# A change to a kernel

A Trainium2 kernel in raw Bass. Each change is traced through the code before it is run; then its result is given, and at the end why.

## The inputs

From the reference program:

~~~python
kernel_name = 'mk_flamingo_gated_d1_seqx_r4_893e5c'
~~~

The reference program's inputs, by name, type and shape:

~~~text
x: float32 [4, 512, 512]
itok_BxS_13_99985: int32 [4, 512]
ctx_2048: float32 [4, 512, 512]
g_xattn: float32 [1]
g_ffn: float32 [1]
L0_ffn_gate_W: float32 [6, 512]
L0_ffn_W1: float32 [6, 512, 352]
L0_ffn_b1: float32 [6, 352]
L0_ffn_W2: float32 [6, 352, 512]
L0_ffn_b2: float32 [6, 512]
~~~

## The kernel

This version passes the check below. Parts that the changes do not touch are left out, as marked.

~~~python
from contextlib import ExitStack
import math
import concourse.bass as bass
from concourse import mybir
FP32 = mybir.dt.float32
FP32R = mybir.dt.float32r
BF16 = mybir.dt.bfloat16
FP16 = mybir.dt.float16
I32 = mybir.dt.int32
U32 = mybir.dt.uint32
U16 = mybir.dt.uint16
ALU = mybir.AluOpType
ACT = mybir.ActivationFunctionType
AX_X = mybir.AxisListType.X
P = 128
EPS = 1e-5
VOCAB = 25000
def at_least(engine, sem, value):
    if not (isinstance(value, int) and value <= 0):
        engine.wait_ge(sem, value)
# ... lines 21 to 26 left out
        self.engine, self.sem, self.counted, self.at = engine, sem, counted, 0
# ... lines 28 to 38 left out
def flamingo_kernel(nc, x, ids, ctx, g_xattn, g_ffn, gate_w, w1, b1, w2, b2, out):
    B, S, D = x.shape
    E = ctx.shape[0]
# ... lines 42 to 44 left out
    KD = D // P
    DS = D + 2
    KF1 = F1 // P
    IDC = N // P
    FIRST_BY_POOL = 3
    FAR = 1024.0
    AFTER_ROWS = E - 1
    WARM = (30, 10, 9, 5)
    TILES = N // P + E - 1
    RING = 7
    AHEAD = 4
    TT = S // P
    EARLY = TT + E - 1
# ... lines 58 to 63 stand in the diff
    MA = F2 - (FC - 1) * P
    MB = P - MA
    LW = F2 - MB - (FC - 1) * P
    TABLES = KD + 2 * FC + 1
    ORDER = (tuple(range(FC)), (0, FC - 1, 1))
    REST = (FC - 1) * P
    W1N = KD * P + KD * REST
    WN = W1N + FC * D
    PARTS = [slice(0, KD * P), slice(KD * P, W1N), slice(W1N, WN)]
    EXPERT_IDS = VOCAB // E
    assert N <= 2048 and AHEAD == E and E + 2 == RING - 1
    assert EARLY < RING + 2 and TILES - 7 > EARLY + 2 and F1 == D and MA % 32 == 0 and FC == 3 and 2 * LW == P and B >= 2
    x_rows = x.rearrange("b s d -> (b s) d")
    x1_rows = nc.dram_tensor("x1_scratch", [N + TILES * P, DS], FP32, kind="Internal").ap()
    with ExitStack() as stack:
        def sb(name, shape, dt=FP32):
            return stack.enter_context(nc.sbuf_tensor(name, shape, dt))
        def sem(name):
            return stack.enter_context(nc.semaphore(name))
        banks = [stack.enter_context(nc.psum_tensor(f"bank{i}", [P, 512], FP32)) for i in range(8)]
        hT_ps, aT_ps, y_ps, z_ps = banks[0:4]
        t_ps, hid_ps, o_ps = banks[0:2], (z_ps, y_ps), banks[4:8]
        weights = (nc.sbuf_base + 31) // 32 * 32
        w_raw = [sb(f"w_raw{s}", [P, WN]) for s in range(2)]
        w_hi = [sb(f"w_hi{s}", [P, WN], FP32R) for s in range(2)]
# ... lines 89 to 94 stand in the diff
        aT_lo = sb("aT_lo", [P, KF1, P], FP32R)
        ident = sb("ident", [P, P])
        neg_ident = sb("neg_ident", [P, P], FP32R)
        ones = sb("ones", [P, P])
        act_last = sb("act_last", [P, S])
        X1B = TT * DS
        CTX = E * KD * F1 * 4
        FIRST = [TT * D * 4, 2 * S * 4, KD * S * 4, KD * S * 4, X1B * 4]
        region = (nc.sbuf_base + 31) // 32 * 32
        sb("region", [P, (2 * CTX + sum(FIRST)) // 4])
        def at(name, shape, dt, offset):
            return nc.alloc_sbuf_tensor_at(name, shape, dt, offset=region + offset)
        ctx_hi = at("ctx_hi", [P, E * KD * F1], FP32R, 0)
        ctx_lo = at("ctx_lo", [P, E * KD * F1], FP32R, CTX)
        raw_ctx = at("raw_ctx", [P, E, KF1, D], FP32, 2 * CTX)
        place = [2 * CTX + sum(FIRST[:i]) for i in range(len(FIRST))]
        h2 = at("h2", [P, TT * D], FP32, place[0])
        act = at("act", [P, 2, S], FP32, place[1])
        h2T_hi0 = at("h2T_hi0", [P, KD * S], FP32R, place[2])
        h2T_lo0 = at("h2T_lo0", [P, KD * S], FP32R, place[3])
        x1_even = at("x1_even", [P, X1B], FP32, place[4])
# ... lines 116 to 123 stand in the diff
            return y_ps if j == 0 else z_ps
        x1_odd = at("x1_odd", [P, X1B], FP32, (2 * KD + FC) * S * 4)
        x1_third = at("x1_third", [P, X1B], FP32, CTX + (2 * KD + FC) * S * 4)
        words = at("words", [P, TT, 2, D], U16, place[2])
        words_T = at("words_T", [P, TT, 2 * KD, P], U16, place[3])
        joined = [at(f"joined{i}", [P, KD * S], FP32, CTX + i * KD * S * 4) for i in range(2)]
        def x1_of(b, start, size):
            return (x1_even, x1_odd, x1_third)[b % 3][:, start:start + size]
        def by_dma(b):
            return 1 < b < B
        def mix_bank(b):
            return t_ps[1] if b else o_ps[0]
# ... lines 136 to 149 left out
        gw_rows = nc.alloc_sbuf_tensor_at("gw_rows", [NE, D], FP32, offset=w_lo1 + 2 * KD * P * 4)
        b1_rows = nc.alloc_sbuf_tensor_at("b1_rows", [NE, 4 * P], FP32, offset=w_lo1 + 2 * KD * P * 4 + D * 4)
        tables = sb("tables", [P, TABLES * NE])
        gwT = tables[:, 0:KD * NE].rearrange("p (k e) -> p k e", e=NE)
        b2_rows = sb("b2_rows", [P, D])
# ... lines 155 to 159 left out
        x_ring = sb("x_ring", [P, RING * DS])
        used = [IDC * 2 * TILES // 2]
        def table(*shape):
            start = used[0]
            used[0] = start + math.prod(shape)
            assert used[0] <= WN - D
# ... lines 166 to 257 left out
        gathered = [sem(f"gathered{r}") for r in range(RING)]
        scattered = [sem(f"scattered{r}") for r in range(RING)]
        ve_ready, rstd_ready = sem("ve_ready"), sem("rstd_ready")
        h_ready, hT_done, hT_hi_done, hT_lo_done = sem("h_ready"), sem("hT_done"), sem("hT_hi_done"), sem("hT_lo_done")
        z_done, silu_done, a_ready = sem("z_done"), sem("silu_done"), sem("a_ready")
# ... lines 263 to 265 left out
        h2T_done, h2T_hi_done, h2T_lo_done = sem("h2T_done"), sem("h2T_hi_done"), sem("h2T_lo_done")
        logit_done, neg_max_ready = sem("logit_done"), sem("neg_max_ready")
        expo_done, gate_ready, mix1_ready = sem("expo_done"), sem("gate_ready"), sem("mix1_ready")
        mix_spread, mix_ready = sem("mix_spread"), sem("mix_ready")
        w1_here = [sem(f"w1_here{s}") for s in range(2)]
        w1_rest_here = [sem(f"w1_rest_here{s}") for s in range(2)]
        w2_here = [sem(f"w2_here{s}") for s in range(2)]
        hi_done = [sem(f"hi_done{s}") for s in range(2)]
        lo_done = [sem(f"lo_done{s}") for s in range(2)]
        hid_done, gelu_done, a2_ready = sem("hid_done"), sem("gelu_done"), sem("a2_ready")
        pair_done, o_done, o_taken, out_stored = sem("pair_done"), sem("o_done"), sem("o_taken"), sem("out_stored")
# ... lines 277 to 282 stand in the diff
        ctx_rest_done, ctx_lo_by_act = sem("ctx_rest_done"), sem("ctx_lo_by_act")
        block = stack.enter_context(nc.Block())
        W1_REST_DMAS, W2_DMAS = (2, 1), (3, 9)
        def b1_of(s, c, rows, e):
            place = (KD + s * FC + c) * NE
            return tables[rows, place:place + NE][:, bass.ds(e, 1)]
        def halves_of(b, t):
            if b == B - 1 and t == TT - 1:
                return [slice(0, D // 2), slice(D // 2, D)]
            return [slice(0, D)]
        def store_rows(engine, b, t, cols, taken):
# ... lines 294 to 305 left out
        def _(sp):
            sp.dma_start(ids_i[:, :], ids.rearrange("b s -> (b s)").rearrange("(p c) -> p c", c=IDC)).then_inc(ids_here, 16)
            for e in range(E):
                if e == AFTER_ROWS:
                    sp.wait_ge(gathered[0], 16)
                sp.dma_start(raw_ctx[:, e], ctx[e].rearrange("(k p) d -> p k d", p=P)).then_inc(ctx_here[e], 16)
            for counted in primed:
                sp.sem_inc(counted, 1)
            def load_x1(b):
                for t in range(TT):
                    sp.dma_start(x1_of(b, t * DS, DS),
                                 x1_rows[bass.ds(b * S + t * P, P), :]).then_inc(x1_here[t], 16)
            def load_experts(b):
                wait_apart(sp, gate_ready, b + 1, waited)
                full = (FC - 1) * P
                chosen = [sp.value_load(top_idx[0:1, s:s + 1], min_val=0, max_val=NE - 1) for s in range(2)]
# ... lines 322 to 329 left out
                last = slice(W1N + (FC - 1) * D, WN)
                blocks = [raw[:, W1N:W1N + (FC - 1) * D].rearrange("p (c d) -> p c d", d=D) for raw in w_raw]
                if b > 0:
                    sp.wait_ge(lo_done[0], len(PARTS) * b)
                sp.dma_start(part_of(first, 0), w1_cols(one, 0, P)).then_inc(w1_here[0], 16)
                sp.dma_start(rest_of(first, 0, P + MA), w1_cols(one, P, F2)).then_inc(w1_rest_here[0], 16)
                sp.dma_start(rest_of(first, P + MA, REST), w1_cols(two, 0, MB)).then_inc(w1_rest_here[0], 16)
                sp.dma_start(blocks[0], w2_blocks(one, 0)).then_inc(w2_here[0], 16)
                sp.dma_start(first[0:MA, last], w2_rows(one, full, F2)).then_inc(w2_here[0], 16)
                sp.dma_start(first[MA:P, last], w2_rows(two, 0, MB)).then_inc(w2_here[0], 16)
                if b > 0:
                    sp.wait_ge(lo_done[1], len(PARTS) * b)
                sp.dma_start(part_of(second, 0), w1_cols(two, MB, MB + P)).then_inc(w1_here[1], 16)
                sp.dma_start(rest_of(second, 0, P + LW), w1_cols(two, MB + P, F2)).then_inc(w1_rest_here[1], 16)
                sp.dma_start(blocks[1], w2_blocks(two, MB)).then_inc(w2_here[1], 16)
                for half in range(2):
                    sp.dma_start(second[half * LW:(half + 1) * LW, last], w2_rows(two, F2 - LW, F2)).then_inc(w2_here[1], 16)
                for e, rows in ((one, (64, 65, 96)), (two, (66, 67, 97))):
                    for row in rows:
                        sp.dma_start(b2_rows[row:row + 1, :], b2[bass.ds(e, 1), :]).then_inc(w2_here[1], 16)
# ... lines 350 to 358 stand in the diff
            def turn_words(b):
                for t in range(TT):
                    sp.wait_ge(words_made, TT * (b - 2) + t + 1)
                    sp.dma_start_transpose(words_T[:, t], words[:, t].rearrange("p g d -> p (g d)")).then_inc(words_turned[t], 16)
            sp.wait_ge(tiles_landed, TILES)
            load_x1(1)
            for t in range(TT):
                sp.wait_ge(x1_here[t], 32)
            load_x1(2)
            for b in range(0, B - 1):
                load_experts(b + 1)
# ... lines 370 to 372 left out
                if b + 3 < B:
                    wait_primed(sp, out_stored, 16 * TT * (b + 1))
                    for t in range(TT):
                        sp.wait_ge(x1_here[t], 16 * (b + 3))
                    load_x1(b + 3)
            store(B - 1)
            wait_primed(sp, out_stored, 16 * (TT * B + 1))
        @block.gpsimd
        def _(pool):
# ... lines 382 to 398 left out
            pool.tensor_tensor(bias_mask[:, 0:2], bias_mask[:, 0:2], bias_mix[:, 0:2], ALU.add).then_inc(masks_made, 1)
# ... lines 400 to 402 left out
            def gather(j, r):
                pool.indirect_dma_start(x_ring[:, r * DS:r * DS + D], None, x_rows,
                                        bass.IndirectOffsetOnAxis(get_rows[:, j:j + 1], 0)).then_inc(gathered[r], 16)
            def inverse_root(j):
                pool.wait_ge(ve_ready, j + 1)
                pool.tensor_tensor(rstd1[:, :], ve1[:, :], half[:, 0:1],
                                   ALU.pow).then_inc(rstd_ready, 1)
            def scatter(j, r):
                pool.wait_ge(x1_ready, j + 1)
                deviation = x_ring[:, (r + 1) * DS - 1:(r + 1) * DS]
                chain.run(pool.tensor_tensor(deviation, deviation, half[:, 0:1], ALU.pow), apart=True)
                pool.indirect_dma_start(x1_rows, bass.IndirectOffsetOnAxis(put_rows[:, j:j + 1], 0),
                                        x_ring[:, r * DS:(r + 1) * DS], None).then_inc(scattered[r], 16)
            def landed(j):
                pool.wait_ge(scattered[j % RING], 16 * (j // RING) + 16)
                pool.sem_inc(tiles_landed, 1)
            pool.wait_ge(first_routed, 2)
            for j in range(E):
                gather(j, j)
            inverse_root(0)
            inverse_root(1)
# ... lines 424 to 429 left out
            run(pool.tensor_scalar(own_tile[:, :], own_tile[:, :], 1.0 / P, -1.0, ALU.mult, ALU.add))
            run(pool.tensor_tensor(own_tile[:, :], own_tile[:, :], far[:, :], ALU.add))
# ... lines 432 to 434 left out
                run(pool.tensor_scalar(jump[:, e, :], own_tile[:, :], ntile[:, e:e + 1], shift[:, e:e + 1], ALU.is_ge, ALU.mult))
            run(pool.tensor_tensor(jump[:, :, :], jump[:, :, :], by_expert(starts[:, 0:E]), ALU.add))
            inverse_root(2)
            run(pool.tensor_tensor(jump[:, :, :], jump[:, :, :], member[:, :, :], ALU.mult))
            run(pool.tensor_tensor(jump[:, 0:2, :], jump[:, 0:2, :], jump[:, 2:4, :], ALU.add))
            run(pool.tensor_tensor(ahead[:, :], jump[:, 0, :], jump[:, 1, :], ALU.add))
            pool.tensor_tensor(ptile[:, :], own_tile[:, :], ahead[:, :], ALU.add).then_inc(ptile_made, 1)
            inverse_root(E - 1)
            pool.wait_ge(routed, 2)
            gather(E, E)
            scatter(0, 0)
# ... lines 446 to 461 stand in the diff
            chain = Chain(dve, dve_step, waited)
            run = chain.run
            dve.memset(ones_h[:, :], 1.0).then_inc(ones_made, 1)
            dve.memset(ones[:, :], 1.0).then_inc(ones_made, 1)
            dve.wait_ge(iota_made, 3)
            dve.tensor_copy(part[:, :], part_i[:, :]).then_inc(part_made, 1)
            run(dve.tensor_copy(col[:, :], col_i[:, :]))
            dve.wait_ge(part_made, 1)
            dve.tensor_scalar(ident[:, :], col[:, :], part[:, 0:1], None, ALU.is_equal).then_inc(consts_made, 1)
            dve.tensor_scalar(below[:, :], col[:, :], part[:, 0:1], None, ALU.is_gt).then_inc(consts_made, 1)
            dve.tensor_scalar(neg_ident[:, :], col[:, :], part[:, 0:1], -1.0, ALU.is_equal, ALU.mult).then_inc(consts_made, 1)
# ... lines 473 to 489 left out
            with nc.allow_low_precision(reason="counts up to the number of columns are exact in bfloat16"):
                dve.tensor_reduce(rowcnt[:, :], member[:, :, :], AX_X, ALU.add).then_inc(rowcnt_done, 1)
            flat = member[:, :, :].rearrange("p e c -> p (e c)")
            run(dve.tensor_tensor_scan(scan0[:, 1:1 + E * IDC], ones[:, 0:E * IDC], flat, 0.0, ALU.mult, ALU.add))
# ... lines 494 to 499 left out
            ranked = chain.sign(dve.scalar_tensor_tensor(base[:, :], prefix, -1.0, scan0[:, 0:E * IDC:IDC], ALU.add, ALU.subtract))
            tiles = chain.sign(dve.tensor_scalar(cnt_i[:, :], counts, 1.0, -1.0, ALU.max, ALU.add))
            chain.wait(ranked)
            ranked = chain.sign(dve.tensor_tensor(ranks[:, :, :], scan[:, :, :], by_expert(base[:, :]), ALU.add))
# ... lines 504 to 510 left out
            with nc.allow_low_precision(reason="ranks are whole numbers below the number of rows"):
                ranked = chain.sign(dve.tensor_reduce(rank_i[:, :], ranks[:, :, :].rearrange("p e c -> p c e"), AX_X, ALU.add))
# ... lines 513 to 529 left out
            dve.tensor_tensor_scan(ends[:, :], ones[:, 0:2 * E], ntile[:, :], float(E), ALU.mult, ALU.add).then_inc(ext_made, 1)
# ... lines 531 to 537 left out
            def ring_row(j, start, size):
                return x_ring[:, bass.ds((j % RING) * DS + start, size)]
            def rows_statistics(j):
                dve.wait_ge(gathered[j % RING], 16 * (j // RING) + 16)
                run(dve.bn_stats(stats1[:, :], ring_row(j, 0, D)), apart=True)
                run(dve.bn_aggr(mv1[:, :], stats1[:, :]))
                dve.tensor_scalar(ve1[:, :], mv1[:, 1:2], EPS, None, ALU.add).then_inc(ve_ready, 1)
            def add(j, bank):
                dve.wait_ge(y_done, j + 1)
                place = ring_row(j, 0, D)
                dve.scalar_tensor_tensor(place, bank[:, :], tg[:, 0:1], place, ALU.mult, ALU.add).then_inc(y_taken, 1)
            def statistics(j):
                wait_apart(dve, y_taken, j + 1, waited)
                run(dve.bn_stats(stats2[:, :], ring_row(j, 0, D)), apart=True)
                run(dve.bn_aggr(mv2[:, :], stats2[:, :]))
                dve.tensor_tensor(ring_row(j, D, 2), mv2[:, :], eps_row[:, :], ALU.add).then_inc(x1_ready, 1)
            def residual(j, bank=y_ps):
                add(j, bank)
# ... lines 556 to 568 stand in the diff
                dve.wait_ge(aT_hi_done, j + 1)
                dve.tensor_tensor(lo[:, :, :].rearrange("p k t -> p (k t)"), bank[:, :],
                                  hi[:, :, :].rearrange("p k t -> p (k t)").bitcast(FP32),
                                  ALU.subtract).then_inc(aT_lo_done, 1)
            def up(j):
                dve.wait_ge(silu_done, j + 1)
                dve.tensor_tensor(a[:, :], z_bank(j)[:, :], a[:, :], ALU.mult).then_inc(a_ready, 1)
            def ctx_low(n):
                dve.wait_ge(ctx_hi_done, n + 1)
                dve.tensor_tensor(ctx_lo[:, n * F1:(n + 1) * F1], o_ps[n % 4][:, :],
                                  ctx_hi[:, n * F1:(n + 1) * F1].bitcast(FP32), ALU.subtract).then_inc(ctx_lo_done, 1)
            for n in range(2, 8):
                ctx_low(n)
            rows_statistics(0)
            ctx_low(8)
            normalise(0)
            rows_statistics(1)
            ctx_low(9)
            dve.wait_ge(tg_done, 1)
            h_low(0)
            normalise(1)
            ctx_low(10)
            ctx_low(11)
            h_low(1)
            rows_statistics(2)
            up(0)
            normalise(2)
            rows_statistics(3)
# ... lines 597 to 606 left out
            a_low(0)
            h_low(2)
            up(1)
            normalise(3)
            ctx_low(12)
            chain.wait(ended_by)
            ended_by = chain.sign(dve.tensor_reduce(te[:, :], ended[:, :, 0:2 * E - 1], AX_X, ALU.add))
            ctx_low(13)
            chain.wait(ended_by)
            dve.scalar_tensor_tensor(te_i[:, :], ended[:, :, E - 1], -float(E), te[:, :], ALU.mult, ALU.add).then_inc(te_made, 1)
            residual(0)
            ctx_low(14)
# ... lines 619 to 625 stand in the diff
                        normalise(j + 1)
                    add(j - 2, y_ps)
                    rows_statistics(j + 2)
                    statistics(j - 2)
# ... lines 630 to 635 stand in the diff
                        residual(j - 2)
                    h_low(j + 1)
                    up(j)
                    rows_statistics(j + 2)
            def ffn_normalise(b, ts=range(TT)):
                at_least(dve, h2T_done, KD * min(b, 2))
                at_least(dve, words_made, TT * (b - 2))
                for t in ts:
                    dve.wait_ge(x1_here[t], 16 * b + 16)
                    dve.tensor_scalar(h2[:, t * D:(t + 1) * D], x1_of(b, t * DS, D), x1_of(b, t * DS + D, 1),
                                      x1_of(b, t * DS + D + 1, 1), ALU.subtract, ALU.mult).then_inc(h2_ready, 1)
            def ffn_h_low(b, banks, ks=range(KD)):
                for k in ks:
                    dve.wait_ge(h2T_hi_done, KD * b + k + 1)
                    hi, lo = h2T_of(b, k)
                    turned = joined[b % 2][:, k * S:(k + 1) * S] if by_dma(b) else banks[k % len(banks)][:, :]
                    dve.tensor_tensor(lo, turned, hi.bitcast(FP32), ALU.subtract).then_inc(h2T_lo_done, 1)
            def scale_logits(b):
                dve.wait_ge(logit_done, b + 1)
                run(dve.tensor_scalar(logit[:, :], t_ps[0][0:1, 0:NE], 1.0 / S, None, ALU.mult))
                dve.tensor_reduce(neg_max[:, :], logit[:, :], AX_X, ALU.max, negate=True).then_inc(neg_max_ready, 1)
# ... lines 657 to 662 left out
            def mixing(b):
                run(dve.tensor_tensor(tsum[:, :], top[:, 0:1], top[:, 1:2], ALU.add))
# ... lines 665 to 668 left out
            def spread_mix(b):
# ... lines 670 to 675 left out
                dve.tensor_reduce(bias_of[LW:P, b % 2:b % 2 + 1], bias_mix[LW:P, :], AX_X, ALU.add).then_inc(mix_ready, 1)
            def split_low(b, s, piece):
                place = (1, 2, 0)[piece] if s == 1 and by_dma(b + 1) else piece
                dve.wait_ge(hi_done[s], len(PARTS) * b + place + 1)
                raw, hi, lo = w_raw[s], w_hi[s], w_lo[s]
                if s == 0 or piece == 0:
                    dve.tensor_tensor(part_of(lo, piece), part_of(raw, piece), part_of(hi, piece).bitcast(FP32),
                                      ALU.subtract).then_inc(lo_done[s], 1)
                elif piece == 1:
                    dve.tensor_tensor(rest_of(hi, P + LW, REST), rest_of(raw, P, P + LW), rest_of(hi, P, P + LW).bitcast(FP32),
                                      ALU.subtract)
                    dve.tensor_tensor(rest_of(lo, 0, P), rest_of(raw, 0, P), rest_of(hi, 0, P).bitcast(FP32),
                                      ALU.subtract).then_inc(lo_done[s], 1)
                else:
                    dve.tensor_tensor(lo[:, W1N:WN - D], raw[:, W1N:WN - D], hi[:, W1N:WN - D].bitcast(FP32),
                                      ALU.subtract).then_inc(lo_done[s], 1)
            def split_low_last(b):
                dve.wait_ge(hi_done[1], len(PARTS) * (b + 1))
                raw, hi, lo = w_raw[1], w_hi[1], w_lo[1]
                last = slice(WN - D, WN)
                dve.tensor_tensor(lo[MA:P, last], b2_rows[MA:P, :], lo[MA:P, last].bitcast(FP32), ALU.subtract)
                dve.tensor_tensor(lo[0:LW, last], raw[0:LW, last], hi[0:LW, last].bitcast(FP32), ALU.subtract)
            def fold(b):
                dve.wait_ge(half_copied, b + 1)
                bank = hid_ps[(FC + ORDER[1].index(FC - 1)) % 2]
                dve.tensor_tensor(act[0:LW, 0, :], bank[0:LW, :], act[0:LW, 0, :], ALU.add).then_inc(folded, 1)
# ... lines 702 to 720 left out
                src = act[:, c % 2, :] if c < FC - 1 else act_last[:, :]
                column = (b % 2) * 3 + (s if c < FC - 1 else 2)
                w = mix[:, column:column + 1]
                run(dve.tensor_scalar(a2_hi[:, c, :], src, w, None, ALU.mult))
                dve.scalar_tensor_tensor(a2_lo[:, c, :], src, w, a2_hi[:, c, :].bitcast(FP32),
                                         ALU.mult, ALU.subtract).then_inc(a2_ready, 1)
            def finish(b):
                for t in range(TT):
                    dve.wait_ge(o_done, TT * b + t + 1)
                    for cols in halves_of(b, t):
                        place = x1_of(b, t * DS + cols.start, cols.stop - cols.start)
                        dve.tensor_tensor(place, o_ps[t][:, cols], place, ALU.add).then_inc(o_taken, 1)
# ... lines 733 to 748 stand in the diff
                if j == PREP + 3:
                    choose(0)
                if PREP + 3 <= j:
                    ffn_h_low(0, o_ps, [j - PREP - 3])
                if j == TILES - 1:
                    dve.wait_ge(masks_made, 7)
                    spread_mix(0)
                if j == PREP + 5:
                    mixing(0)
                    split_low(0, 0, 0)
                    split_low(0, 0, 1)
                if j == TILES - 1:
                    split_low(0, 0, 2)
            a_low(TILES - 1, hT_ps, hT_hi, hT_lo)
# ... lines 763 to 804 left out
        def _(sc):
# ... lines 806 to 809 left out
            def h_high(j):
                sc.wait_ge(hT_done, j + 1)
                at_least(sc, z_done, j if j > 1 else 0)
                sc.activation(hT_of(j)[0][:, :, :].rearrange("p k t -> p (k t)"), hT_bank(j)[:, :], ACT.Copy).then_inc(hT_hi_done, 1)
            def a_high(j):
                sc.wait_ge(aT_done, j + 1)
                at_least(sc, y_done, j)
                sc.activation(aT_hi[:, :, :].rearrange("p k t -> p (k t)"), aT_ps[:, :], ACT.Copy).then_inc(aT_hi_done, 1)
            def silu_of(j):
                sc.wait_ge(z_done, j + 1)
                sc.activation(a[:, :], z_bank(j)[:, :], ACT.Silu).then_inc(silu_done, 1)
# ... lines 821 to 823 left out
            def ctx_high(n):
                sc.wait_ge(ctxT_done, n + 1)
                sc.activation(ctx_hi[:, n * F1:(n + 1) * F1], o_ps[n % 4][:, :], ACT.Copy).then_inc(ctx_hi_done, 1)
            def ctx_low_alone(n):
                sc.wait_ge(ctx_rest_done, BY_ACT.index(n) + 1)
                sc.activation(ctx_lo[:, n * F1:(n + 1) * F1], o_ps[n % 4][:, :], ACT.Copy).then_inc(ctx_lo_by_act, 1)
# ... lines 830 to 839 left out
            for n in range(4, 8):
                ctx_high(n)
            sc.wait_ge(gwT_done, 1)
            sc.activation(tables[:, :], y_ps[:, 0:TABLES * NE], ACT.Copy).then_inc(gwT_copied, 1)
            for n in range(8, 12):
                ctx_high(n)
            h_high(0)
            h_high(1)
            silu_of(0)
            a_high(0)
            h_high(2)
# ... lines 851 to 860 stand in the diff
                        turned = joined[b % 2][:, k * S:(k + 1) * S]
                    else:
                        sc.wait_ge(h2T_done, KD * b + k + 1)
                        turned = banks[k % len(banks)][:, :]
                    sc.activation(h2T_of(b, k)[0], turned,
                                  ACT.Identity, accum_out=hsum[:, k:k + 1]).then_inc(h2T_hi_done, 1)
            def part_words(b, ts):
                for t in ts:
                    sc.wait_ge(h2_ready, TT * b + t + 1)
                    if b > 2:
                        sc.wait_ge(words_turned[t], 16 * (b - 2))
                    sc.activation(words[:, t], h2[:, t * D:(t + 1) * D].bitcast(U16).rearrange("p (d g) -> p g d", g=2),
                                  ACT.Copy).then_inc(words_made, 1)
            def join_words(b, ts):
                for t in ts:
                    sc.wait_ge(words_turned[t], 16 * (b - 1))
                    to = joined[b % 2][:, :].bitcast(U16).rearrange("p (k s g) -> p g k s", k=KD, g=2)
                    sc.activation(to[:, :, :, t * P:(t + 1) * P], words_T[:, t].rearrange("p (g k) s -> p g k s", g=2),
                                  ACT.Copy).then_inc(words_joined, 1)
            def exponents(b):
                sc.wait_ge(neg_max_ready, b + 1)
                sc.activation(expo[:, :], logit[:, :], ACT.Exp, bias=neg_max[:, 0:1],
                              accum_out=esum[:, 0:1]).then_inc(expo_done, 1)
            def split_high(b, s, piece):
# ... lines 885 to 888 left out
                if s == 1 and piece == 2:
                    sc.activation(w_lo[1][LW:P, WN - D:WN], b2_rows[LW:P, :], ACT.Copy)
                sc.activation(part_of(w_hi[s], piece, s), part_of(w_raw[s], piece, s), ACT.Copy).then_inc(hi_done[s], 1)
            def gelu_of(b, s, c, chosen):
# ... lines 893 to 897 left out
                                  bias=b1_of(s, c, slice(0, P), chosen[s])).then_inc(gelu_done, 1)
                elif s == 0:
                    sc.wait_ge(hid_done, 2 * FC * b + k + 1)
                    sc.activation(act_last[0:MA, :], hid_ps[k % 2][0:MA, :], ACT.Gelu, bias=b1_of(0, c, slice(0, MA), chosen[0]))
                    sc.activation(act_last[MA:P, :], hid_ps[k % 2][MA:P, :], ACT.Gelu,
                                  bias=b1_of(1, FC, slice(MA, P), chosen[1])).then_inc(gelu_done, 1)
                else:
                    sc.wait_ge(hid_done, 2 * FC * b + k + 1)
                    wait_primed(sc, a2_ready, (2 * b + 1) * FC + 1)
                    sc.activation(act[0:LW, 0, :], hid_ps[k % 2][LW:P, :], ACT.Copy).then_inc(half_copied, 1)
                    sc.wait_ge(folded, b + 1)
# ... lines 909 to 920 stand in the diff
                    exponents(0)
                    bring_tables(ACT.Silu)
                if j == PREP + 5:
                    split_high(0, 0, 0)
                    split_high(0, 0, 1)
            sc.wait_ge(aT_done, TILES)
            sc.activation(hT_hi[:, :, :].rearrange("p k t -> p (k t)"), hT_ps[:, :], ACT.Copy).then_inc(aT_hi_done, 1)
            sc.wait_ge(gwT_copied, 1)
            def batch(b, more):
                bring_tables(ACT.Gelu)
                wait_apart(sc, gate_ready, b + 1, waited)
# ... lines 932 to 967 left out
        def _(pe):
# ... lines 969 to 983 left out
            def turn_small_tables():
                pe.wait_ge(gw_here, 32)
                for k in range(KD):
                    pe.transpose(y_ps[:, k * NE:(k + 1) * NE], gw_rows[:, k * P:(k + 1) * P], ident[0:NE, 0:NE])
                pe.wait_ge(b1_padded, 2)
                starts = [MA, MA + P, MA + 2 * P, MA + MB, MA + MB + P, MA + MB + 2 * P, 0]
                for c, start in enumerate(starts):
                    last = pe.transpose(y_ps[:, (KD + c) * NE:(KD + c + 1) * NE], b1_rows[:, start:start + P], ident[0:NE, 0:NE])
# ... lines 992 to 1003 left out
            def transpose_h(j):
                pe.wait_ge(h_ready, j + 1)
                at_least(pe, hT_lo_done, j if j > 1 else 0)
                for k in range(KD):
                    last = pe.transpose(hT_bank(j)[:, k * P:(k + 1) * P], h[:, k * P:(k + 1) * P], ident[:, :])
                last.then_inc(hT_done, 1)
            def transpose_a(j, bank=aT_ps):
                pe.wait_ge(a_ready, j + 1)
                if j == 0:
                    pe.wait_ge(hT_lo_done, 2)
                at_least(pe, aT_lo_done, j)
# ... lines 1015 to 1019 left out
            def expert_product(e, dst, src_hi, src_lo, lo_done, count, first_wait=None, middle=None, between=None):
                def product(k, src, weights, first, last):
                    return pe.matmul(dst[:, :], src[:, k, :], weights[:, bass.ds(e * (KD * F1) + k * F1, F1)],
# ... lines 1023 to 1041 left out
            def first_product(j, e, middle=None):
# ... lines 1043 to 1045 left out
                pe.wait_ge(hT_hi_done, j + 1)
                at_least(pe, a_ready, j if j > 1 else 0)
                if j < E:
                    pe.wait_ge(ctx_hi_done, (j + 1) * KD)
                hi, lo = hT_of(j)
                expert_product(e, z_bank(j), hi, lo, hT_lo_done, j + 1, low_context if j < E else None,
                               middle).then_inc(z_done, 1)
            def second_product(j, e, between=None):
                pe.wait_ge(aT_hi_done, j + 1)
                at_least(pe, y_taken, j)
                expert_product(e, y_ps, aT_hi, aT_lo, aT_lo_done, j + 1, between=between).then_inc(y_done, 1)
# ... lines 1057 to 1097 left out
            transpose_a(0)
            transpose_h(2)
            transpose_ctx(12)
            transpose_ctx(13)
            second_product(0, 0)
            transpose_ctx(14)
            transpose_ctx(15)
            pe.wait_ge(tile_hot_done, 1)
            pe.wait_ge(ctx_lo_done, by_dve_until(13))
            invert(o_ps[0], slot_hot, tile_hot, LATER).then_inc(rows_done, 1)
            def tile_step(j):
                if j == E:
# ... lines 1110 to 1116 stand in the diff
                    transpose_h(j + 1)
                second_product(j - 1, e_before)
            for j in range(2, PREP):
                tile_step(j)
            def transpose_h2(b, ks):
                pe.wait_ge(h2_ready, TT * b + TT)
                for k in ks:
                    if k == 1:
                        pe.wait_ge(mix_ready, b)
                    pe.wait_ge(h2T_lo_done, KD * b + max(k - 1, 0))
                    for t in range(TT):
                        last = pe.transpose(t_ps[k % 2][:, t * P:(t + 1) * P],
                                            h2[:, t * D + k * P:t * D + (k + 1) * P], ident[:, :])
                    last.then_inc(h2T_done, 1)
            def transpose_first_h2():
                pe.wait_ge(h2_ready, TT)
                for k in range(KD):
                    for t in range(TT):
                        last = pe.transpose(o_ps[k][:, t * P:(t + 1) * P],
                                            h2[:, t * D + k * P:t * D + (k + 1) * P], ident[:, :])
                    last.then_inc(h2T_done, 1)
# ... lines 1138 to 1144 stand in the diff
                        pe.wait_ge(neg_max_ready, b)
                    else:
                        pe.wait_ge(h2T_lo_done, KD * b + KD - 1)
                for k in range(KD):
                    last = pe.matmul(t_ps[0][0:1, 0:NE], hsum[:, k:k + 1], gwT[:, k, :], start=(k == 0), stop=(k == KD - 1))
                last.then_inc(logit_done, 1)
            def spread_mix(b):
                pe.wait_ge(mix1_ready, b + 1)
                if by_dma(b):
                    pe.wait_ge(mix_ready, b)
                pe.matmul(mix_bank(b)[:, 0:6], ones[0:1, :], mix1[:, :], start=True, stop=True).then_inc(mix_spread, 1)
            def hidden_block(b, s, c, k):
# ... lines 1157 to 1184 left out
            def output(b, s, cs, ts=range(TT)):
# ... lines 1186 to 1190 left out
                for t in ts:
                    for c in cs:
                        place = slice(W1N + c * D, W1N + (c + 1) * D)
                        a2 = (a2_hi[:, c, t * P:(t + 1) * P], a2_lo[:, c, t * P:(t + 1) * P])
                        if s == 1 and c == FC - 1:
                            pe.matmul(o_ps[t][:, :], a2[0], w_hi[1][:, place], start=False, stop=False)
                            last = pe.matmul(o_ps[t][:, :], a2[1], w_lo[1][:, place], start=False, stop=False)
                        else:
                            last = split_product(o_ps[t][:, :], a2, (w_hi[s][:, place], w_lo[s][:, place]),
                                                 s == 0 and c == 0, s == 1 and c == ORDER[1][-1])
                    if s == 1 and cs[-1] == ORDER[1][-1]:
                        last.then_inc(o_done, 1)
                return last
            e_before, e = expert_of(PREP - 1), expert_of(PREP)
            for j in range(PREP, TILES):
# ... lines 1206 to 1215 stand in the diff
                    spread_mix(0)
                if j + 1 < TILES:
                    if j == PREP + 2:
                        transpose_first_h2()
                    second_product(j - 1, e_before)
                    e_before, e = e, expert_of(j + 1)
                else:
                    second_product(j - 1, e_before, lambda: transpose_a(TILES - 1, hT_ps))
            pe.wait_ge(a_ready, TILES)
            hidden_block(0, 0, 0, 0)
            pe.wait_ge(aT_hi_done, TILES)
            expert_product(e, aT_ps, hT_hi, hT_lo, aT_lo_done, TILES).then_inc(y_done, 1)
# ... lines 1228 to 1264 left out
~~~

## The check

Each version is built for the chip and then run in the instruction-level simulator with its race detector on. The run must end, and the outputs must be finite and agree with the reference within bounds. A version can fail by a data race, a semaphore race, a deadlock, NaN or inf, wrong values, a read of memory that it has not written, or a refusal by the build. The simulator fills memory that was never written with NaN and refuses most reads of bytes that still belong to an earlier tile.

## Change 1, to the kernel above

~~~diff
--- before.py
+++ after.py
@@ -58,6 +58,7 @@
     PREP = TILES - 7
     PAIRED = range(E + 1, TILES)
     LATER = TILES - E
+    TURNED = E + 3
     BY_ACT = (0, 1)
     BY_DVE = tuple(n for n in range(E * KD) if n not in BY_ACT)
     FC = -(-F2 // P)
@@ -89,6 +90,7 @@
         w_lo = [sb(f"w_lo{s}", [P, WN], FP32R) for s in range(2)]
         h = sb("h", [P, D])
         hT_hi = sb("hT_hi", [P, KD, P], FP32R)
+        hT_lo_at = (nc.sbuf_base + 31) // 32 * 32
         hT_lo = sb("hT_lo", [P, KD, P], FP32R)
         a = sb("a", [P, F1])
         aT_hi = sb("aT_hi", [P, KF1, P], FP32R)
@@ -116,8 +118,14 @@
         w_lo1 = weights + 5 * WN * 4
         hT1_hi = nc.alloc_sbuf_tensor_at("hT1_hi", [P, KD, P], FP32R, offset=w_lo1)
         hT1_lo = nc.alloc_sbuf_tensor_at("hT1_lo", [P, KD, P], FP32R, offset=w_lo1 + KD * P * 4)
+        row_words = nc.alloc_sbuf_tensor_at("row_words", [P, 2, 2, D], U16, offset=weights + 3 * WN * 4)
+        row_words_T = nc.alloc_sbuf_tensor_at("row_words_T", [P, 2, 2 * KD, P], U16, offset=weights + 3 * WN * 4 + 8 * D)
+        hT_joined = [nc.alloc_sbuf_tensor_at("hT_joined0", [P, KD * P], FP32, offset=hT_lo_at),
+                     nc.alloc_sbuf_tensor_at("hT_joined1", [P, KD * P], FP32, offset=w_lo1 + KD * P * 4)]
+        def turned(j):
+            return TURNED <= j < TILES
         def hT_of(j):
-            return (hT1_hi, hT1_lo) if j == 1 else (hT_hi, hT_lo)
+            return (hT1_hi, hT1_lo) if j == 1 or (turned(j) and j % 2) else (hT_hi, hT_lo)
         def hT_bank(j):
             return aT_ps if j == 1 else hT_ps
         def z_bank(j):
@@ -277,6 +285,8 @@
         pads_made, waited = sem("pads_made"), sem("waited")
         b1_padded, masks_made = sem("b1_padded"), sem("masks_made")
         half_copied, folded = sem("half_copied"), sem("folded")
+        row_words_made, row_words_joined = sem("row_words_made"), sem("row_words_joined")
+        row_words_turned = [sem(f"row_words_turned{i}") for i in range(2)]
         words_made, words_joined = sem("words_made"), sem("words_joined")
         words_turned = [sem(f"words_turned{t}") for t in range(TT)]
         tiles_landed, warmed = sem("tiles_landed"), sem("warmed")
@@ -350,9 +360,16 @@
             def store(b):
                 for t in range(TT):
                     store_rows(sp, b, t, halves_of(b, t)[0], TT * b + t + 1)
+            def turn_row_words(js):
+                for j in js:
+                    sp.wait_ge(row_words_made, j - TURNED + 1)
+                    sp.dma_start_transpose(row_words_T[:, j % 2], row_words[:, j % 2].rearrange("p g d -> p (g d)")).then_inc(
+                        row_words_turned[j % 2], 16)
             sp.wait_ge(ctxT_done, E * KD)
+            turn_row_words(range(TURNED, EARLY + TURNED))
             sp.wait_ge(tiles_landed, EARLY)
             load_x1(0)
+            turn_row_words(range(EARLY + TURNED, TILES))
             sp.wait_ge(rows_done, 1)
             sp.wait_ge(pads_made, 2)
             load_experts(0)
@@ -446,16 +463,26 @@
             inverse_root(AHEAD)
             gather(E + 1, E + 1)
             gather(E + 2, E + 2)
-            for j in range(1, TILES):
+            for j in range(1, TURNED - AHEAD):
                 paired = j + 2 in PAIRED or j + 3 in PAIRED
-                if paired and j + AHEAD < TILES:
+                if paired:
                     inverse_root(j + AHEAD)
                 scatter(j, j % RING)
-                if not paired and j + AHEAD < TILES:
+                if not paired:
                     inverse_root(j + AHEAD)
+                landed(j - 1)
+                gather(j + RING - 1, (j - 1) % RING)
+            for j in range(TURNED - AHEAD, TILES):
                 landed(j - 1)
                 if j + RING - 1 < TILES:
                     gather(j + RING - 1, (j - 1) % RING)
+                if j == TURNED - AHEAD:
+                    inverse_root(j + AHEAD)
+                if j > TURNED - AHEAD and j + AHEAD + 1 < TILES:
+                    inverse_root(j + AHEAD + 1)
+                scatter(j, j % RING)
+                if j == TURNED - AHEAD:
+                    inverse_root(j + AHEAD + 1)
             landed(TILES - 1)
         @block.vector
         def _(dve):
@@ -556,13 +583,15 @@
                 statistics(j)
             def normalise(j):
                 dve.wait_ge(rstd_ready, j + 1)
-                at_least(dve, hT_done, j)
+                at_least(dve, hT_done, min(j, TURNED))
+                at_least(dve, row_words_made, j - TURNED)
                 dve.tensor_scalar(h[:, :], ring_row(j, 0, D), mv1[:, 0:1], rstd1[:, :],
                                   ALU.subtract, ALU.mult).then_inc(h_ready, 1)
             def h_low(j):
                 dve.wait_ge(hT_hi_done, j + 1)
                 hi, lo = hT_of(j)
-                dve.tensor_tensor(lo[:, :, :].rearrange("p k t -> p (k t)"), hT_bank(j)[:, :],
+                source = hT_joined[j % 2] if turned(j) else hT_bank(j)
+                dve.tensor_tensor(lo[:, :, :].rearrange("p k t -> p (k t)"), source[:, :],
                                   hi[:, :, :].rearrange("p k t -> p (k t)").bitcast(FP32),
                                   ALU.subtract).then_inc(hT_lo_done, 1)
             def a_low(j, bank=aT_ps, hi=aT_hi, lo=aT_lo):
@@ -619,7 +648,21 @@
             dve.wait_ge(rows_done, 1)
             rows_of(slice(E, TILES), o_ps[0], LATER, routed)
             ctx_low(15)
+            def row_step(j):
+                add(j - 2, y_ps)
+                a_low(j - 1)
+                if j + 3 < TILES:
+                    rows_statistics(j + 3)
+                statistics(j - 2)
+                if j + 3 < TILES:
+                    normalise(j + 3)
+                up(j)
+                if j + 1 < TILES:
+                    h_low(j + 1)
             for j in range(2, PREP):
+                if j >= TURNED - 1:
+                    row_step(j)
+                    continue
                 a_low(j - 1)
                 if j in PAIRED or j + 1 in PAIRED:
                     if j not in PAIRED:
@@ -630,6 +673,9 @@
                     up(j)
                     normalise(j + 2)
                     h_low(j + 1)
+                    if j == TURNED - 2:
+                        rows_statistics(j + 3)
+                        normalise(j + 3)
                 else:
                     if j > 2:
                         normalise(j + 1)
@@ -733,16 +779,7 @@
             for j in range(PREP, TILES):
                 if j == PREP + 3:
                     scale_logits(0)
-                add(j - 2, y_ps)
-                a_low(j - 1)
-                if j + 2 < TILES:
-                    rows_statistics(j + 2)
-                statistics(j - 2)
-                up(j)
-                if j + 2 < TILES:
-                    normalise(j + 2)
-                if j + 1 < TILES:
-                    h_low(j + 1)
+                row_step(j)
                 if j < PREP + 2:
                     half_of_batch = TT // 2 * (j - PREP)
                     ffn_normalise(0, range(half_of_batch, half_of_batch + TT // 2))
@@ -851,10 +888,31 @@
             silu_of(1)
             for n in range(12, 16):
                 ctx_high(n)
+            def part_row(j):
+                sc.wait_ge(h_ready, j + 1)
+                at_least(sc, row_words_turned[j % 2], 16 * ((j - TURNED) // 2))
+                sc.activation(row_words[:, j % 2], h[:, :].bitcast(U16).rearrange("p (d g) -> p g d", g=2),
+                              ACT.Copy).then_inc(row_words_made, 1)
+            def join_row(j):
+                sc.wait_ge(row_words_turned[j % 2], 16 * ((j - TURNED) // 2 + 1))
+                sc.wait_ge(z_done, j - 1)
+                to = hT_joined[j % 2][:, :].bitcast(U16).rearrange("p (k s g) -> p g k s", k=KD, g=2)
+                sc.activation(to, row_words_T[:, j % 2].rearrange("p (g k) s -> p g k s", g=2), ACT.Copy).then_inc(row_words_joined, 1)
+                sc.wait_ge(row_words_joined, j - TURNED + 1)
+                sc.activation(hT_of(j)[0][:, :, :].rearrange("p k t -> p (k t)"), hT_joined[j % 2][:, :], ACT.Copy).then_inc(hT_hi_done, 1)
+            def tile_step(j):
+                a_high(j - 1)
+                if turned(j + 1):
+                    join_row(j + 1)
+                silu_of(j)
+                if j + 1 < TURNED:
+                    h_high(j + 1)
+                if j == TURNED - 2:
+                    part_row(TURNED)
+                if turned(j + 3):
+                    part_row(j + 3)
             for j in range(2, PREP):
-                a_high(j - 1)
-                silu_of(j)
-                h_high(j + 1)
+                tile_step(j)
             def ffn_h_high(b, banks):
                 for k in range(KD):
                     if by_dma(b):
@@ -909,12 +967,12 @@
                     sc.activation(act_last[0:LW, :], act[0:LW, 0, :], ACT.Gelu,
                                   bias=b1_of(1, c, slice(0, LW), chosen[1])).then_inc(gelu_done, 1)
             for j in range(PREP, TILES):
-                a_high(j - 1)
                 if j == TILES - 1:
+                    a_high(j - 1)
                     split_high(0, 0, 2)
-                silu_of(j)
-                if j + 1 < TILES:
-                    h_high(j + 1)
+                    silu_of(j)
+                else:
+                    tile_step(j)
                 if j == PREP + 2:
                     ffn_h_high(0, o_ps)
                 if j == PREP + 3:
@@ -1110,7 +1168,7 @@
                     pe.wait_ge(te_made, 1)
                 e_before, e = expert_of(j - 1), expert_of(j)
                 transpose_a(j - 1)
-                if j in PAIRED:
+                if j in PAIRED and not turned(j + 1):
                     transpose_h(j + 1)
                 first_product(j, e)
                 if j not in PAIRED:
@@ -1138,7 +1196,7 @@
             def logits(b):
                 if isinstance(b, int) and b == 0:
                     pe.wait_ge(h2T_hi_done, KD)
-                    pe.wait_ge(hT_lo_done, PREP + 4)
+                    pe.wait_ge(hT_lo_done, TURNED)
                 else:
                     pe.wait_ge(h2T_hi_done, KD * b + KD)
                     if by_dma(b):
@@ -1206,10 +1264,6 @@
                 if j == PREP + 3:
                     logits(0)
                 transpose_a(j - 1)
-                if j == PREP + 3:
-                    pe.wait_ge(neg_max_ready, 1)
-                if j + 1 < TILES:
-                    transpose_h(j + 1)
                 first_product(j, e)
                 if j == TILES - 1:
                     pe.wait_ge(h2T_lo_done, 1)
~~~

### Trace

1. The hunks, in order.
 - Constants: `TURNED = E + 3`.
 - Allocation: `hT_lo_at`; `row_words` and `row_words_T` at `weights + 3 * WN * 4`; `hT_joined` over `hT_lo` and `hT1_lo`; `hT_of` alternates by parity for turned tiles.
 - Semaphores: `row_words_made`, `row_words_joined`, `row_words_turned[2]`.
 - SP: `turn_row_words`, before and after `load_x1(0)`.
 - Pool: order of `inverse_root`, `scatter`, `landed`, `gather` from tile 3 on.
 - DVE: `normalise`, `h_low`, new `row_step`, extra statistics at `TURNED - 2`.
 - ACT: `part_row`, `join_row`, `tile_step`.
 - PE: `transpose_h` stops at tile 6; the waits in `logits` and on `neg_max_ready` change.

2. Sizes. `AHEAD == E` and `E + 2 == RING - 1` give E = 4. The 16 context transposes give KD = 4, so D = F1 = 512. Taking N = 2048 and TT = 4, TILES = 19, PREP = 12, EARLY = 7, TURNED = 7, PAIRED = 5..18. Turned tiles are 7..18.

3. Placement. Index 3 from `weights` is `w_hi[1]`. `row_words` is 2·2·512·2 = 4096 bytes, `row_words_T` 2·8·128·2 = 4096 bytes, starting 8·D = 4096 later. WN = 512 + 1024 + 1536 = 3072 words, 12288 bytes, so both fit. The later owner is `split_high(0, 1, ...)` on ACT, after the last `join_row(18)`, which has waited for the last transpose. The buffer that `table(...)` draws from is in left-out lines, so an overlap there cannot be checked. `hT1_hi` and `hT1_lo` fill the first 4096 bytes of `w_lo1`; `gw_rows` starts just after them.

4. Data layout. `part_row` puts word g of element d at `row_words[s, g, d]`. The transpose gives block `g*KD + k` holding [d in block, s]. `join_row` writes it to `(k s g)`, so each fp32 is rebuilt with low word first, at column k·128 + s, which is what `transpose_h` put in `hT_ps`. U16 values through the fp32 datapath of ScalarE are exact. Dtype is 2-byte, destination SBUF, queue SP, as the Trainium skill's DMA page demands of a transpose; all transposes are on one SP stream.

5. Can `row_words` or `row_words_T` be overwritten early? Slot 1: `part_row(9)` waits `row_words_turned[1]` ≥ 16·((9−7)//2) = 16, the transpose of tile 7. Transpose 9 waits `row_words_made` ≥ 3, raised by `part_row(9)` in ACT `tile_step(6)`, after `join_row(7)` in the same step. `join_row` itself waits `row_words_joined`, so its read of `row_words_T` is complete. The last one, 18: slot 0, 16·5 = 80 from tiles 8..16, and `join_row(18)` waits 96. Two transposes never share a semaphore in flight.

6. `h` overwritten early? `normalise(7)` waits `hT_done` ≥ 7, transposes 0..6, and PE does issue 6 at j = 5 because `turned(6)` is false. `normalise(8)` waits `row_words_made` ≥ 1, the read of tile 7; `normalise(18)` waits 11, tile 17. Closed by `at_least(dve, row_words_made, j - TURNED)`.

7. Double buffer of hT. `join_row(8)` writes `hT_lo` bytes and `hT_hi`; `z_done` ≥ 7 means product 6 has finished. `join_row(7)` writes `hT1`, last read by product 1; its wait is `z_done` ≥ 6. For 18, `z_done` ≥ 17 covers product 16. `h_low` then reads `hT_joined` and writes the same bytes in place after `hT_hi_done` ≥ j + 1, which comes after ACT's rounding copy has read them. Input and output are the same address exactly, two-source fp32, for which the Trainium skill's Vector page gives only 1×, so each element is read before its own write. PE waits `hT_lo_done` ≥ j + 1 before it reads the low half.

8. `mv1`, `ve1`, `rstd1` are single. Step 5 on DVE: statistics 7, `normalise(7)`, `h_low(6)`, statistics 8, `normalise(8)`. Row 6: statistics 9, `normalise(9)`. Statistics j always follow `normalise(j - 1)`, which waited for `rstd_ready` ≥ j, so Pool has read the old `ve1`, and Pool rewrites `rstd1` only after `ve_ready`. No conflict.

9. Pool order. j = 1: scatter 1, root 5, gather 7. j = 2: root 6, scatter 2, gather 8. j = 3: landed 2, gather 9, root 7, scatter 3, root 8. j = 4: landed 3, gather 10, root 9, scatter 4. j = 13: root 18; then none. DVE asks in the order statistics 7, `statistics(3)`, `normalise(7)`, statistics 8, `normalise(8)`, statistics 9, `statistics(4)`: the same order. Row j needs gather j + 3, issued in Pool iteration j − 3 after landed j − 4, whose `statistics(j-4)` is in row j − 2. Slot (j+3) % 7 held tile j − 4, so it is free.

10. A cycle among ACT, PE, DVE and SP? In step j, ACT does `a_high(j-1)`, `join_row(j+1)`, silu j, `part_row(j+3)`. `join_row(j+1)` needs words made at step j − 2 and product j − 1. Product j needs `h_low(j)` from row j − 1. `normalise(j+3)` stands before `up(j)` and needs `part_row(j+2)`, made at ACT step j − 1. `part_row(j+3)` needs only that normalise. At step 5, `part_row(7)` follows `h_high(6)`, which needs transpose 6 and not `h_low(6)`; `normalise(8)` then proceeds. No cycle.

11. SP. Transposes 7..13 precede `load_x1(0)`; `part_row(13)` is at ACT step 10, while `ffn_normalise(0)` first needs x1 after row 12. Transposes 14..18 precede `load_experts(0)`; `part_row(18)` is at ACT step 15, before `exponents(0)`, and needs `normalise(18)` in row 15. DVE enters row 15 after `scale_logits(0)`, which needs `logits(0)` on PE, which needs `ffn_h_high` from step 14. None of these needs `load_experts`, whose first user is `split_high(0, 0, 0)` at j = 17. Closed.

12. PE bank 0. `logits(0)` writes `t_ps[0]`, which is `hT_ps`. Its last turned-by-PE reader is `h_low(6)`, so `hT_lo_done` ≥ 7 is the right count. The removed `neg_max_ready` wait guarded the next `transpose_h`, now gone. The next writer is `transpose_a(18, hT_ps)`, which waits `a_ready` ≥ 19, raised on DVE long after `scale_logits(0)` read the bank and signalled through its chain. ACT later writes `hT_hi` only after `aT_done` ≥ 19, hence after product 18.

13. End: `w_lo[1]` is written by batch work after tile 17's product; `a_low(TILES-1)` uses `hT_lo` after tile 18 (even), as before. `hT_hi_done` still gets one increment per tile, in order.

14. Weighing. No race or cycle shows in the printed code. The riskiest new access is the in-place reuse of `hT_lo` as `hT_joined`, closed by `sc.wait_ge(z_done, j - 1)` and the `hT_hi_done` wait. What remains is the unseen contents of `w_hi[1]` during routing, where an unordered early table would show as a data race. The forecast is a pass.

Verdict before the run: it passes the check (chance of passing: 77 in 100).

### Result

The version deadlocked.

~~~text
DeadlockException: Deadlock detected!
simulate(): machine quiescent with 17 timeline(s) still parked — deadlock:
  core 0 I-1046: parked on SemWait { wait: SyncWait { sync_type: semaphore, id: 160, ant_name: Some("aT_hi_done"), wait_mode: sem_ge_imm, wait_value: Some(5), wait_reg: None }, receive_overhead_ns: 7 }
  core 0 I-1877: parked on SemWait { wait: SyncWait { sync_type: semaphore, id: 152, ant_name: Some("h_ready"), wait_mode: sem_ge_imm, wait_value: Some(8), wait_reg: None }, receive_overhead_ns: 8 }
  core 0 I-3073: parked on SemWait { wait: SyncWait { sync_type: semaphore, id: 160, ant_name: Some("aT_hi_done"), wait_mode: sem_ge_imm, wait_value: Some(5), wait_reg: None }, receive_overhead_ns: 12 }
[cut]
~~~

## Trying a fix

The printed waits are `h_ready` ≥ 8 and, twice, `aT_hi_done` ≥ 5; the rest is cut. The first fits `part_row(7)` on ACT; the others fit `a_low(4)` on DVE and `second_product(4)` on PE, though which is which is not printed. In ACT `tile_step(4)`, `turned(j + 3)` is already true for 7, so the added guard issues `part_row(7)` there. `normalise(7)` stands in DVE row 5, behind `a_low(4)`; that needs `a_high(4)`, the first work of ACT step 5. The cycle closes. The `j == TURNED - 2` line issues `part_row(7)` again, in the place the schedule intends; a second call would also miscount `row_words_made`. The general guard must therefore start at row 8. Dropping the special call instead would leave the cycle.

~~~diff
--- before.py
+++ after.py
@@ -910,5 +910,5 @@
                 if j == TURNED - 2:
                     part_row(TURNED)
-                if turned(j + 3):
+                if TURNED < j + 3 < TILES:
                     part_row(j + 3)
             for j in range(2, PREP):
~~~

ACT now leaves step 4 without row 7, runs `a_high(4)`, and issues rows 7 and 8 at step 5, after DVE can normalise them. Rows 9 to 18 follow one per step, so `row_words_made` ends at 12 and matches SP's waits and the slot counts. The patch adds no access. What remains is a fault that the deadlock hid: a left-out table in the reused `w_hi[1]` bytes, or an unordered bank access. A pass is likely. Chance of passing: 82 in 100.

The patched version passed the check.

The pass confirms that ACT reaches `a_high(4)`, and that no later fault shows in the simulator; the patched version was not run on a chip. It cures the fault with no added wait and gives up no intended overlap. No other printed call needs the same mend. The concern about a left-out table was a guess.

## Why change 1 failed

An engine issues in order, so a parked wait also holds back every later instruction of its queue that others need. This follows from the code's waits. Before the change, ACT ended step 4 with `h_high(5)`, whose `normalise(5)` stands in DVE's trip 4 and so needs nothing from ACT's step 5. A chip would hang too, though this was not run there: the Trainium skill's page on hangs names unsatisfiable waits.

The trace in hindsight. Step 10 went wrong. It stated "At step 5, `part_row(7)` follows `h_high(6)`" and that `part_row(j+3)` "needs only that normalise". It took step 5 for the first trip on which ACT parts a row, and never evaluated `if turned(j + 3)` for j = 4. The special line for `TURNED - 2` should have raised the question of whether the general line already covered tile 7; listing the ACT calls of both trips would have shown the double call.

Step 5 shares the slip: "Transpose 9 waits `row_words_made` ≥ 3, raised by `part_row(9)`" counts one increment per tile. So does step 6: "`normalise(18)` waits 11, tile 17" fails if tile 7 is counted twice, since the eleventh increment would then be tile 16's. Both counts hold in the patched version. Step 10's "No cycle" and step 14's "No race or cycle shows in the printed code" are false for the same reason: the lines that close the cycle are all printed. Step 2 took N = 2048 and TT = 4; the deadlock does not depend on them.

To carry over. When a software-pipelined step gets both a general condition on a later tile and a special line for the first such tile, evaluate the general condition on the special line's trip and on every trip before it, and check each early call's wait against what the producing engine must first receive.
